# A change to a kernel

A Trainium2 kernel in raw Bass. Each change is traced through the code before it is run; then its result is given, and at the end why.

## The inputs

From the reference program:

~~~python
kernel_name = 'mk_xattn_ffn_d1_seqx_r8_d4f3e3'
~~~

The reference program's inputs, by name, type and shape:

~~~text
x: float32 [8, 56, 256]
ctx_2048: float32 [8, 1500, 256]
mask_BxS2_ik0: int32 [8, 1500]
L0_xattn_Wq: float32 [256, 256]
L0_xattn_bq: float32 [256]
L0_xattn_Wk: float32 [256, 256]
L0_xattn_bk: float32 [256]
L0_xattn_Wv: float32 [256, 256]
L0_xattn_bv: float32 [256]
L0_xattn_Wo: float32 [256, 256]
L0_xattn_bo: float32 [256]
L0_xattn_ln_gamma: float32 [256]
L0_xattn_ln_beta: float32 [256]
L0_xattn_residual_scale: float32 []
L0_ffn_gate_w: float32 [256, 64]
L0_ffn_bias: float32 [64]
L0_ffn_w_gate: float32 [64, 256, 96]
L0_ffn_w_up: float32 [64, 256, 96]
L0_ffn_w_down: float32 [64, 96, 256]
L0_ffn_ws_gate: float32 [256, 96]
L0_ffn_ws_up: float32 [256, 96]
L0_ffn_ws_down: float32 [96, 256]
~~~

## The kernel

This version passes the check below. Parts that the changes do not touch are left out, as marked.

~~~python
from contextlib import ExitStack
import concourse.bass as bass
from concourse import mybir
F32 = mybir.dt.float32
I32 = mybir.dt.int32
BF16 = mybir.dt.bfloat16
F32R = mybir.dt.float32r
ALU = mybir.AluOpType
ACT = mybir.ActivationFunctionType
AX = mybir.AxisListType
B, S, H = 8, 56, 256
NH, HD = 16, 16
T = 1500
CH = 12
PAIRS = CH // 2
TP = T // CH
TPE = TP + TP % 2
PARTS = 3
CPP = CH // PARTS
TOK = B * S
NT = 4
TT = TOK // NT
KH = 2
HPH = NH // KH
HPG = HPH // 2
GR = HPG * HD
# ... lines 27 to 36 left out
EARLY = NT - 1
LIMIT = 10000.0
# ... lines 39 to 42 left out
def build(nc, x, ctx_in, mask_in, Wq, bq, Wk, bk, Wv, bv, Wo, bo, gamma, beta, rs, gate_w, rbias,
          w_gate, w_up, w_down, ws_gate, ws_up, ws_down, out):
    with ExitStack() as st:
        def sb(name, shape, dt=F32):
            return st.enter_context(nc.sbuf_tensor(name, shape, dt))
        def sem(name):
            return st.enter_context(nc.semaphore(name))
        PS = st.enter_context(nc.psum_tensor("PS", [128, 8, 512], F32))
        ident = sb("ident", [128, 128])
        ident_b = sb("ident_b", [128, 128], BF16)
        head_mask = sb("head_mask", [128, HPG])
        before = sb("before", [TT, TT])
# ... lines 55 to 64 left out
        rs_bc = sb("rs_bc", [TT, 1])
        mask_i = sb("mask_i", [TP, B, CH], I32)
        room = sb("room", [128, PARTS * CPP * H + 3 * NH * S + 4 * NH * (HD + 1)])
        room_r = sb("room_r", [128, 2 * NT * H + 2 * NT * GE * SLOT + 4 * TOK + 8 * H], F32R)
        used = [0, 0]
        def place(parts, pattern, rounded=False, **dims):
# ... lines 71 to 75 left out
            return (room_r if rounded else room)[0:parts, at:at + size].rearrange(pattern, **dims)
# ... lines 77 to 79 left out
        p_sb = place(TP, "p (b k q) -> p b k q", b=3, k=KH, q=HPH * S)
# ... lines 81 to 89 left out
        attend = sb("attend", [TP, B, CH])
        sc_scale = sb("sc_scale", [TP, B, CH])
        sc_bias = sb("sc_bias", [TP, B, CH])
# ... lines 93 to 98 left out
        xn = sb("xn", [TT, NT, H])
        xh = sb("xh", [TT, NT, H])
        clean_a = sb("clean_a", [128, NT * H])
        clean_m = sb("clean_m", [128, NT * H], I32)
# ... lines 103 to 105 left out
        q_hi = sb("q_hi", [128, KH, TOK], F32R)
        q_lo = sb("q_lo", [128, KH, TOK], F32R)
        q_bd = place(128, "p (b l k h s) -> p b l k h s", True, b=2, l=2, k=KH, h=HPH, s=S)
# ... lines 109 to 112 left out
        o_all = sb("o_all", [128, NT, B, S])
# ... lines 114 to 116 left out
        o_tok = q_raw[0:TT].rearrange("p k t -> p (k t)")[:, 0:EARLY * NH * (HD + 1)].rearrange(
            "p (i h x) -> p i h x", i=EARLY, h=NH)
        ao = sb("ao", [TT, NT, H])
        delta = sb("delta", [TT, NT, H])
# ... lines 121 to 155 left out
        x_first_in, x_in, b_in, mask_in_s, small_in = sem("x_first_in"), sem("x_in"), sem("b_in"), sem("mask_in"), sem("small_in")
        w_in = [sem(f"w_in{w}") for w in range(4)]
        ctx_loaded = [sem(f"ctx_loaded{j}") for j in range(PARTS)]
        ew_loaded = [sem(f"ew_loaded{j}") for j in range(QUAD)]
        out_done = sem("out_done")
        pool_step, dve_step = sem("pool_step"), sem("dve_step")
        ident_ready, pads_ready, consts = sem("ident_ready"), sem("pads_ready"), sem("consts")
        var_ready, rstd_ready = sem("var_ready"), sem("rstd_ready")
        wT_psum, wT_ready, w_lo_ready = sem("wT_psum"), sem("wT_ready"), sem("w_lo_ready")
        xh_ready, xT_psum, xT_ready = sem("xh_ready"), sem("xT_psum"), sem("xT_ready")
        q_psum, q_saved, qT_ready = sem("q_psum"), sem("q_saved"), sem("qT_ready")
        q_first_ready, qbd_ready, mask_ready = sem("q_first_ready"), sem("qbd_ready"), sem("mask_ready")
        cT_psum, cT_hi_ready, cT_ready = sem("cT_psum"), sem("cT_hi_ready"), sem("cT_ready")
        k_psum, kv_psum, k_raw, k_hi_ready, kT_ready, v_ready = (sem("k_psum"), sem("kv_psum"), sem("k_raw"), sem("k_hi_ready"),
                                                         sem("kT_ready"), sem("v_ready"))
        s_psum, exp_done, p_ready, pv_done, o_saved = (sem("s_psum"), sem("exp_done"), sem("p_ready"),
# ... lines 172 to 178 stand in the diff
        xn_hi_ready, xs_ready = sem("xn_hi_ready"), sem("xs_ready")
        put_ready, putb_ready = sem("put_ready"), sem("putb_ready")
        buf_psum, buf_ready = sem("buf_psum"), sem("buf_ready")
        gu_psum, actg_ready, sw_ready, h_ready = sem("gu_psum"), sem("actg_ready"), sem("sw_ready"), sem("h_ready")
        hT_psum, hT_ready = sem("hT_psum"), sem("hT_ready")
        z_psum, z_saved, eo_ready = sem("z_psum"), sem("z_saved"), sem("eo_ready")
        combined = sem("combined")
        y_ready = sem("y_ready")
        block = st.enter_context(nc.Block())
        turned_bank = PS[:, 0, 0:KH * 2 * TP].rearrange("p (k c t) -> p k c t", k=KH, c=2)
        key_bank = PS[:, 1, 0:KH * 2 * TPE].rearrange("p (j t) -> p j t", j=KH)
        value_bank = PS[0:TP, 2, :].rearrange("p (c d) -> p c d", c=2)
        spare = PS[:, 0:3:2, :]
        first_pair = PS[:, 6:8, :]
        lower, upper = slice(0, GR), slice(GR, 2 * GR)
        def score_banks(n):
            return PS[0:TP, 3 + 2 * (n % 2):5 + 2 * (n % 2), 0:HPH * S]
        def y_bank(i):
            return PS[0:TT, i // 2, (i % 2) * H:(i % 2 + 1) * H]
        buf_banks = PS[:, 2:4, 0:2 * GE * CAP].rearrange("p k (g e s) -> p k g e s", g=2, e=GE)
        gu_bank = PS[:, 4, 0:4 * F].rearrange("p (c u f) -> p c u f", c=2, u=2)
        sw_bank = PS[:, 4, 4 * F:4 * F + 12].rearrange("p (c e w) -> p c e w", c=2, e=2)
        hT_bank = PS[0:F, 5, 0:GE * SLOT]
        def after(eng, s, value):
            if isinstance(value, int) and value <= 0:
                return
            eng.wait_ge(s, value)
        ctx_v = ctx_in.rearrange("b (p c) d -> b p c d", c=CH)
# ... lines 207 to 212 left out
        def _(sp):
            def load_ctx(b, j):
                sp.dma_start(ctx_sb[:, j], ctx_v[b, :, j * CPP:(j + 1) * CPP, :]).then_inc(ctx_loaded[j], 16)
            def load_experts(g, c):
                for u, w in enumerate((wg_v, wu_v)):
# ... lines 218 to 230 left out
            small = ((bo_bc, bo), (gamma_bc, gamma), (beta_bc, beta), (rbias_bc, rbias), (rs_bc, rs))
# ... lines 232 to 239 left out
            with sp.Fori(1, B) as b:
                for j in range(PARTS):
                    sp.wait_ge(cT_psum, b * PAIRS - PAIRS + (j + 1) * CPP // 2)
# ... lines 243 to 252 left out
        def _(pool):
            done = [0]
            def step(ins):
                done[0] += 1
                ins.then_inc(pool_step, 1)
                pool.wait_ge(pool_step, done[0])
# ... lines 259 to 264 left out
            step(nc.gpsimd.memset(head_mask[:], 1.0))
            for r, rows in enumerate((lower, upper)):
                step(nc.gpsimd.affine_select(out=head_mask[rows], in_=head_mask[rows], compare_op=ALU.is_ge, fill=0.0,
                                             base=0, pattern=[[-HD, HPG]], channel_multiplier=1))
                step(nc.gpsimd.affine_select(out=head_mask[rows], in_=head_mask[rows], compare_op=ALU.is_ge, fill=0.0,
                                             base=HD - 1, pattern=[[HD, HPG]], channel_multiplier=-1))
            nc.gpsimd.memset(v_sb[:, :, :, HD:], 1.0).then_inc(pads_ready, 1)
            def inverse_roots(i0, i1, count):
                pool.wait_ge(var_ready, count)
                nc.gpsimd.tensor_tensor(rstd[:, i0:i1], var_eps[:, i0:i1], neg_half[:, i0:i1], ALU.pow).then_inc(rstd_ready, 1)
            inverse_roots(0, 1, 1)
            pool.wait_ge(ident_ready, 1)
            nc.gpsimd.tensor_copy(ident_b[:], ident[:])
# ... lines 278 to 295 stand in the diff
            nc.gpsimd.iota(slot_no[:], pattern=[[1, SLOT]], base=0, channel_multiplier=0,
                           allow_small_or_imprecise_dtypes=True).then_inc(consts, 1)
            inverse_roots(1, NT, 2)
            pool.wait_ge(qT_ready, 2)
            pool.wait_ge(small_in, 9 * 16)
            nc.gpsimd.tensor_tensor(x_sb[:], x_sb[:], beta_bc[:].unsqueeze(1).to_broadcast([TT, NT, H]), ALU.add
                                    ).then_inc(xb_ready, 1)
# ... lines 303 to 308 stand in the diff
                pool.wait_ge(xn_hi_ready, count)
                nc.gpsimd.tensor_tensor(xn_lo[:, i0:i1], xn[:, i0:i1], xn_hi[:, i0:i1].bitcast(F32),
                                        ALU.subtract).then_inc(xs_ready, 1)
            token_rest(0, EARLY, 1)
            inverse_roots(EARLY, NT, 5)
            inverse_roots(EARLY, NT, 6)
            token_rest(EARLY, NT, 2)
            def narrow(g, c):
                pool.wait_ge(put_ready, g + 1)
                after(pool, z_psum, (g - 2) * 3 + 2)
                after(pool, gu_psum, g - 1)
                p = put[:, c % 2].bitcast(F32).rearrange("p i e s -> p i (e s)")
                nc.gpsimd.tensor_tensor(put_b[:, c % 2], p, p, ALU.mult).then_inc(putb_ready, 1)
# ... lines 322 to 327 left out
        def _(act):
# ... lines 329 to 331 left out
            act.dma_start(mask_i[:], mask_in.rearrange("b (p c) -> p b c", c=CH)).then_inc(mask_in_s, 16)
            act.wait_ge(ident_ready, 1)
            nc.scalar.activation(warm[:], ident[0:1, 0:1], ACT.Exp)
            def weight_in(w, dst):
                act.wait_ge(wT_psum, w + 1)
                nc.scalar.copy(dst, PS[:, 3 + w % 3, :].rearrange("p (k o) -> p k o", k=KH)).then_inc(wT_ready, 1)
# ... lines 338 to 341 left out
            def exp_logits(i0, i1, count):
                act.wait_ge(logit_psum, count)
                nc.scalar.activation(neg[:, i0:i1], PS[0:TT, 0, i0 * E:i1 * E].rearrange("p (i e) -> p i e", i=i1 - i0),
# ... lines 345 to 348 left out
                nc.scalar.copy(cT_hi[:, m % 2, :, :, 0:TP], turned_bank).then_inc(cT_hi_ready, 1)
            def keys_hi(n, m):
                act.wait_ge(k_raw, n + 1)
                after(act, s_psum, n * 2 - 2)
                for group, rows in enumerate((lower, upper)):
                    nc.scalar.copy(k_split[rows, m % 2, :, group], kT[rows]).then_inc(k_hi_ready, 1)
            def exps(n, b, c):
                act.wait_ge(s_psum, n + 1)
                after(act, pv_done, n - 2)
                nc.scalar.activation(p_sb[:, c % 3], score_banks(c), ACT.Exp, bias=sc_bias[:, b, c:c + 1],
                                     scale=sc_scale[:, b, c:c + 1]).then_inc(exp_done, 1)
# ... lines 360 to 369 stand in the diff
                if u == 10:
                    exp_logits(0, EARLY, 1)
            def batch(b, last, beside=nothing, before_it=0):
                for m in range(PAIRS):
                    n = b * PAIRS + m
                    exps(n * 2, b, 2 * m)
                    beside(before_it + m)
                    if m + 1 < PAIRS or not last:
                        keys_hi(n + 1, m + 1)
                    exps(n * 2 + 1, b, 2 * m + 1)
                    if m + 2 < PAIRS or not last:
# ... lines 381 to 391 left out
            batch(1, False, queries_beside, PAIRS)
# ... lines 393 to 395 left out
            batch(B - 1, True, rest_beside, PAIRS)
            def token_hi(i0, i1, count):
                act.wait_ge(xh_ready, count)
                nc.scalar.copy(xn_hi[:, i0:i1], xn[:, i0:i1]).then_inc(xn_hi_ready, 1)
            token_hi(0, EARLY, 3)
            turned_rows(EARLY, NT, spare, aoT_psum, 2, aoT_ready)
            turned_rows(EARLY, NT, spare, xT_psum, 4, xT_ready)
# ... lines 403 to 405 left out
            nc.scalar.activation(sh_g, PS[0:F, 3, 0:TOK], ACT.Silu).then_inc(shg_ready, 1)
            def group(g, c):
# ... lines 408 to 411 left out
                for p in range(2):
                    act.wait_ge(z_psum, g * 3 + p + 1)
                    nc.scalar.copy(putT[:, c % 2, p], PS[:, 6 + (3 * c + p) % 2, 0:TOK // 2].bitcast(BF16)
# ... lines 415 to 419 left out
                nc.scalar.copy(eo_hi[:, c % 2], PS[:, 6 + (3 * c + 2) % 2, :].rearrange("p (k d) -> p k d", k=2)
                               ).then_inc(z_saved, 1)
            for c in range(QUAD):
                group(c, c)
            with act.Fori(1, GROUPS // QUAD) as q:
                for c in range(QUAD):
                    group(q * QUAD + c, c)
        @block.vector
        def _(dve):
            done = [0]
            def step(ins):
                done[0] += 1
                ins.then_inc(dve_step, 1)
                dve.wait_ge(dve_step, done[0])
            def clean_bounds(dst, src, parts, cols):
                a, m = clean_a[0:parts, 0:cols], clean_m[0:parts, 0:cols]
                nc.vector.tensor_scalar(m, src, 0.0, 0.0, ALU.mult, ALU.is_equal)
                nc.vector.tensor_scalar(a, src, 0.0, LIMIT, ALU.max, ALU.min)
                step(nc.vector.tensor_scalar(dst, src, 0.0, -LIMIT, ALU.min, ALU.max))
            def clean_join(dst, src, parts, cols):
                a, m = clean_a[0:parts, 0:cols], clean_m[0:parts, 0:cols]
                step(nc.vector.tensor_tensor(dst, dst, a, ALU.add))
                step(nc.vector.copy_predicated(dst, m, src))
            def add_delta(i0, i1, count):
                for i in range(i0, i1):
                    ins = nc.vector.scalar_tensor_tensor(out=xn[:, i], in0=delta[:, i], scalar=mv[:, i, 0:1], in1=gamma_bc[:],
                                                         op0=ALU.subtract, op1=ALU.mult)
                step(ins)
                dve.wait_ge(xb_ready, 1)
                dve.wait_ge(rstd_ready, count)
                for i in range(i0, i1):
                    ins = nc.vector.scalar_tensor_tensor(out=x1[:, i], in0=xn[:, i], scalar=rstd[:, i:i + 1], in1=x_sb[:, i],
                                                         op0=ALU.mult, op1=ALU.add)
                step(ins)
            def moments(i0, i1, src):
# ... lines 455 to 460 left out
                nc.vector.tensor_scalar(var_eps[:, i0:i1], mv[:, i0:i1, 1], EPS, None, ALU.add).then_inc(var_ready, 1)
            def normalise(i0, i1, dst, src, count):
                dve.wait_ge(rstd_ready, count)
                for i in range(i0, i1):
                    ins = nc.vector.tensor_scalar(dst[:, i], src[:, i], mv[:, i, 0:1], rstd[:, i:i + 1],
                                                  ALU.subtract, ALU.mult)
# ... lines 467 to 473 left out
            normalise(0, 1, xn, x_sb, 1)
            clean_bounds(xh[:, 0], xn[:, 0], TT, H)
            clean_join(xh[:, 0], xn[:, 0], TT, H)
            nc.vector.memset(den[:], 0.0).then_inc(xh_ready, 1)
            def weight_lo(w):
                dve.wait_ge(wT_ready, w + 2)
                nc.vector.tensor_tensor(wkv_lo[:, w], PS[:, 4 + w, :].rearrange("p (k o) -> p k o", k=KH),
# ... lines 481 to 485 left out
            step(nc.vector.tensor_scalar(sc_scale[:], attend[:], 1.0 / HD ** 0.5, None, ALU.mult))
            nc.vector.tensor_scalar(sc_bias[:], attend[:], 50.0, -50.0, ALU.mult, ALU.add).then_inc(mask_ready, 1)
# ... lines 488 to 493 left out
            def keys(n, m):
                dve.wait_ge(k_psum, n + 1)
                after(dve, kT_ready, n * 2)
                nc.vector.tensor_tensor(kT[:], key_bank, bqk[:, 1].unsqueeze(2).to_broadcast([128, KH, 2 * TPE]),
                                        ALU.add).then_inc(k_raw, 1)
            def keys_lo(n, m):
                after(dve, s_psum, n * 2 - 2)
                for group, (rows, to) in enumerate(((lower, upper), (upper, lower))):
                    dve.wait_ge(k_hi_ready, n * 2 + group + 1)
                    nc.vector.tensor_tensor(k_split[to, m % 2, :, group], kT[rows], k_split[rows, m % 2, :, group].bitcast(F32),
                                            ALU.subtract).then_inc(kT_ready, 1)
            def values(n, m):
                dve.wait_ge(kv_psum, n + 1)
                after(dve, pv_done, n * 2 - 2)
                nc.vector.tensor_tensor(
                    v_pair[:, m % 2, :, :, 0:HD], value_bank.rearrange("p c (h d) -> p (c h) d", d=HD).rearrange("p (c h) d -> p c h d", c=2),
                    bv_bc[0:TP].rearrange("p (h d) -> p h d", h=NH).unsqueeze(1).to_broadcast([TP, 2, NH, HD]),
                    ALU.add).then_inc(v_ready, 1)
# ... lines 512 to 514 left out
            def sigmoids(i0, i1, count):
                n, tiles = i1 - i0, slice(i0, i1)
                dve.wait_ge(neg_ready, count)
                step(nc.vector.tensor_scalar(neg[:, tiles], neg[:, tiles], 1.0, None, ALU.add))
                step(nc.vector.reciprocal(score[:, tiles], neg[:, tiles]))
                step(nc.vector.tensor_tensor(biased[:, tiles], score[:, tiles], rbias_bc[:].unsqueeze(1).to_broadcast([TT, n, E]), ALU.add))
# ... lines 521 to 525 left out
            def pick_groups(i0, i1):
                tiles = slice(i0, i1)
                step(nc.vector.tensor_tensor(gsc[:, tiles, 0:NG], top_g[:, tiles, :, 0], top_g[:, tiles, :, 1], ALU.add))
                first_best(i0, i1, gsc, g_left, NG, TOPG)
                step(nc.vector.tensor_scalar(g_pick[:, tiles], g_left[:, tiles, 0:NG], TAKEN, None, ALU.is_equal))
                step(nc.vector.tensor_scalar(g_off[:, tiles], g_pick[:, tiles], HUGE, -HUGE, ALU.mult, ALU.add))
# ... lines 532 to 539 left out
            def route_experts(i0, i1):
                n, tiles = i1 - i0, slice(i0, i1)
                cand_g = cand[:, tiles, 0:E].rearrange("p i (k e) -> p i k e", k=NG)
                step(nc.vector.tensor_tensor(cand_g, biased[:, tiles].rearrange("p i (k e) -> p i k e", k=NG),
                                             g_pick[:, tiles].unsqueeze(3).to_broadcast([TT, n, NG, EPG]), ALU.mult))
                step(nc.vector.tensor_tensor(cand_g, cand_g, g_off[:, tiles].unsqueeze(3).to_broadcast([TT, n, NG, EPG]), ALU.add))
                first_best(i0, i1, cand, e_left, E, TOPK)
                nc.vector.tensor_scalar(pick[:, tiles], e_left[:, tiles, 0:E], TAKEN, None, ALU.is_equal).then_inc(pick_ready, 1)
            def token_weights(i0, i1, count):
# ... lines 549 to 551 left out
                step(nc.vector.tensor_tensor(wt, sc, pk, ALU.mult))
                step(nc.vector.tensor_reduce(ws, wt, AX.X, ALU.add))
                step(nc.vector.reciprocal(ws, ws))
                step(nc.vector.tensor_tensor(wt, wt, ws.unsqueeze(2).to_broadcast([TT, n, E]), ALU.mult))
                step(nc.vector.tensor_scalar(wt, wt, SCALE, None, ALU.mult))
            def weight_parts(i0, i1):
                rest, left, parts = wtok[:, i0:i1], w_rest[:, i0:i1], w3[:, i0:i1]
                for part in range(3):
                    step(nc.vector.tensor_copy(parts[:, :, :, part], rest))
                    if part < 2:
                        step(nc.vector.tensor_tensor(left, rest, parts[:, :, :, part], ALU.subtract))
                        rest = left
            def token_slots(i0, i1, count):
                dve.wait_ge(pos_psum, count)
                pos = PS[0:TT, 7 - i0 // EARLY, i0 * E:i1 * E].rearrange("p (i e) -> p i e", i=i1 - i0)
                fit, sl, pk = (t[:, i0:i1] for t in (fits, slot, pick))
                nc.vector.tensor_scalar(fit, pos, float(CAP), None, ALU.is_lt)
                step(nc.vector.tensor_scalar(sl, pos, 1.0, None, ALU.add))
                step(nc.vector.tensor_tensor(fit, fit, pk, ALU.mult))
                step(nc.vector.tensor_tensor(sl, sl, fit, ALU.mult))
                step(nc.vector.tensor_scalar(sl, sl, -1.0, None, ALU.add))
            def clean_bounds2(dst, src, parts, k, cols):
                a, m = (t[0:parts, 0:k * cols].rearrange("p (k c) -> p k c", k=k) for t in (clean_a, clean_m))
                nc.vector.tensor_scalar(m, src, 0.0, 0.0, ALU.mult, ALU.is_equal)
                nc.vector.tensor_scalar(a, src, 0.0, LIMIT, ALU.max, ALU.min)
                step(nc.vector.tensor_scalar(dst, src, 0.0, -LIMIT, ALU.min, ALU.max))
            def clean_join2(dst, src, parts, k, cols):
                a, m = (t[0:parts, 0:k * cols].rearrange("p (k c) -> p k c", k=k) for t in (clean_a, clean_m))
                step(nc.vector.tensor_tensor(dst, dst, a, ALU.add))
                step(nc.vector.copy_predicated(dst, m, src))
            def queries_saved(i0, i1, banks, count):
                dve.wait_ge(q_psum, count)
                for j in range(KH):
                    ins = nc.vector.tensor_scalar(q_raw[:, j, 0:(i1 - i0) * TT], banks[:, j, 0:(i1 - i0) * TT],
                                                  bqk[:, 0, j:j + 1], None, ALU.add).then_inc(q_saved, 1)
                dve.wait_ge(q_saved, KH * count)
            def queries_split(i0, i1):
                cols = slice(i0 * TT, i1 * TT)
                step(nc.vector.tensor_copy(q_hi[:, :, cols], qT[:, :, 0:(i1 - i0) * TT]))
                nc.vector.tensor_tensor(q_lo[:, :, cols], qT[:, :, 0:(i1 - i0) * TT], q_hi[:, :, cols].bitcast(F32),
                                        ALU.subtract).then_inc(qT_ready, 1)
            def attention_output(i0, i1, heads):
                d, r, p = (t[:, i0 * NH:i1 * NH] for t in (den, rden, psum_p))
                step(nc.vector.tensor_copy(d, heads[:, :, HD]))
                step(nc.vector.reciprocal(r, d))
                step(nc.vector.tensor_tensor(p, d, r, ALU.mult))
                step(nc.vector.scalar_tensor_tensor(out=p, in0=p, scalar=1e-8, in1=d, op0=ALU.add, op1=ALU.mult))
                step(nc.vector.reciprocal(r, p))
                nc.vector.tensor_tensor(ao[:, i0:i1].rearrange("p i (h d) -> p (i h) d", d=HD), heads[:, :, 0:HD],
                                        r.unsqueeze(2).to_broadcast([TT, (i1 - i0) * NH, HD]), ALU.mult).then_inc(ao_ready, 1)
            def delta_saved(i0, i1, count):
                dve.wait_ge(od_psum, count)
                for r in range(0, i1 - i0, 2):
                    w = min(2, i1 - i0 - r)
                    ins = nc.vector.tensor_tensor(
                        xn[:, i0 + r:i0 + r + w], spare[0:TT, r // 2, 0:w * H].rearrange("p (i d) -> p i d", i=w),
                        bo_bc[:].unsqueeze(1).to_broadcast([TT, w, H]), ALU.add).then_inc(od_saved, 1)
# ... lines 609 to 615 stand in the diff
                if u == 0:
                    dve.wait_ge(x_in, 16)
# ... lines 618 to 632 stand in the diff
                    dve.wait_ge(oT_psum, u + 1)
# ... lines 634 to 658 stand in the diff
                if u == 7:
                    moments(0, EARLY, x1)
                if u == 8:
                    normalise(0, EARLY, xn, x1, 4)
                    nc.vector.memset(den[:], 0.0).then_inc(xh_ready, 1)
                if u == 10:
# ... lines 665 to 670 stand in the diff
                    more = m + 1 < PAIRS or not last
                    clip(n * 2, 2 * m)
                    beside(before_it + m)
                    if more:
                        keys(n + 1, m + 1)
                        keys_lo(n + 1, m + 1)
                    clip(n * 2 + 1, 2 * m + 1)
                    if m + 2 < PAIRS or not last:
# ... lines 679 to 689 stand in the diff
            nc.vector.memset(PS[:, 7, 0:NT * S], 0.0)
            clean_bounds2(qT[:, :, 0:TT], q_raw[:, :, 0:TT], 128, KH, TT)
# ... lines 692 to 705 stand in the diff
            batch(0, False, queries_beside, queries_between, 0)
            batch(1, False, queries_beside, queries_between, PAIRS)
            with dve.Fori(2, B - 2) as b:
                batch(b, False)
            batch(B - 2, False, rest_beside, rest_between, 0)
            batch(B - 1, True, rest_beside, rest_between, PAIRS)
            d, n = delta[:, EARLY], xn[:, EARLY]
            dve.wait_ge(oT_psum, 3)
            attention_output(EARLY, NT, spare[0:TT, 0].rearrange("p (h x) -> p h x", x=SW))
            route_experts(0, EARLY)
            delta_saved(EARLY, NT, 2)
            dve.wait_ge(od_saved, 3)
            clean_bounds(d, n, TT, H)
            clean_join(d, n, TT, H)
            step(nc.vector.tensor_scalar(d, d, rs_bc[:, 0:1], None, ALU.mult))
            moments(EARLY, NT, delta)
            add_delta(EARLY, NT, 5)
            moments(EARLY, NT, x1)
            normalise(EARLY, NT, xn, x1, 6)
# ... lines 725 to 732 left out
            def routes(q, c):
# ... lines 734 to 736 left out
                nc.vector.tensor_tensor(
                    put[:, c % 2], slot_no[:].unsqueeze(1).unsqueeze(1).to_broadcast([TT, NT, GE, SLOT]),
                    slot[:, :, bass.ds(g * GE, GE)].unsqueeze(3).to_broadcast([TT, NT, GE, SLOT]),
                    ALU.is_equal).then_inc(put_ready, 1)
# ... lines 741 to 745 left out
            def hidden(g, c):
                dve.wait_ge(actg_ready, g + 1)
                for e in range(2):
                    r = slice(e * SLOT, (e + 1) * SLOT)
                    nc.vector.tensor_reduce(slot_w[r, c % 2], sw_bank[r, :, e, :], AX.X, ALU.add).then_inc(sw_ready, 1)
                dve.wait_ge(sw_ready, g * 2 + 2)
                after(dve, hT_psum, g - 1)
                for p in range(2):
                    nc.vector.scalar_tensor_tensor(out=h_sb[:, c % 2, p], in0=act_g[:, c % 2, p],
                                                   scalar=slot_w[:, c % 2, p:p + 1], in1=gu_bank[:, p, 1, :],
                                                   op0=ALU.mult, op1=ALU.mult).then_inc(h_ready, 1)
            def outputs_lo(g, c):
                dve.wait_ge(z_saved, g * 3 + 3)
                after(dve, combined, (g - 1) * 2)
                nc.vector.tensor_tensor(eo_lo[:, c % 2], PS[:, 6 + (3 * c + 2) % 2, :].rearrange("p (k d) -> p k d", k=2),
                                        eo_hi[:, c % 2].bitcast(F32), ALU.subtract).then_inc(eo_ready, 1)
            def quad(q, last):
                for c in range(QUAD):
                    g = q * QUAD + c
                    hidden(g, c)
                    if c % 2 == 1 and (c + 1 < QUAD or not last):
                        gathered(q, c + 1)
                        gathered(q, c + 2)
                    if c + 3 < QUAD or not last:
# ... lines 770 to 778 left out
            nc.vector.tensor_tensor(sh_h, sh_g, PS[0:F, 4, 0:TOK], ALU.mult).then_inc(shh_ready, 1)
# ... lines 780 to 787 left out
            for i in range(2):
                nc.vector.tensor_tensor(y_sb[:, 2 * i:2 * i + 2], PS[0:TT, i, :].rearrange("p (i d) -> p i d", i=2),
                                        x1[:, 2 * i:2 * i + 2], ALU.add).then_inc(y_ready, 1)
        @block.tensor
        def _(pe):
            mm, turn = nc.tensor.matmul, nc.tensor.transpose
            def turn_weight(w):
# ... lines 795 to 797 left out
                for k in range(KH):
                    for o in range(KH):
                        ins = turn(PS[:, 3 + w % 3, k * H + o * 128:k * H + o * 128 + 128],
                                   w_raw[:, w, o, k * 128:k * 128 + 128], ident[:])
                ins.then_inc(wT_psum, 1)
            def turn_rows(i0, i1, src, banks, s):
                for k in range(KH):
                    for i in range(i0, i1):
                        ins = turn(banks[:, k, (i - i0) * TT:(i - i0 + 1) * TT], src[:, i, k * 128:(k + 1) * 128],
                                   ident[0:TT, 0:TT])
                ins.then_inc(s, 1)
# ... lines 809 to 815 left out
            def turn_output(tiles):
                for r, i in enumerate(tiles):
                    for g in range(NT):
                        ins = turn(spare[0:TT, r, g * 128:(g + 1) * 128],
                                   o_all[:, g, 2 * i:2 * i + 2, :].rearrange("p b s -> p (b s)"), ident[:])
                ins.then_inc(oT_psum, 1)
            def project_output(i0, i1, count):
                pe.wait_ge(aoT_ready, KH * count)
                for i in range(i0, i1):
                    r = i - i0
                    for k in range(KH):
                        ins = mm(spare[0:TT, r // 2, (r % 2) * H:(r % 2 + 1) * H], xT[:, k, i * TT:(i + 1) * TT],
                                 wT[:, 1, k, :], start=(k == 0), stop=(k == KH - 1))
                ins.then_inc(od_psum, 1)
            def logits(i0, i1, count):
                pe.wait_ge(xT_ready, KH * count)
                for i in range(i0, i1):
                    for k in range(KH):
                        ins = mm(PS[0:TT, 0, i * E:(i + 1) * E], xT[:, k, i * TT:(i + 1) * TT], gate_sb[:, k, :],
# ... lines 835 to 846 left out
            def project_keys(n, m):
# ... lines 848 to 850 left out
                for j in range(KH):
# ... lines 852 to 854 left out
                    for t, (w, c) in enumerate(terms):
                        ins = mm(key_bank[:, j, :], w, c, start=(t == 0), stop=(t == len(terms) - 1))
                ins.then_inc(k_psum, 1)
            def project_values(n, m):
                after(pe, v_ready, n)
                for c in range(2):
# ... lines 861 to 863 left out
                    for t, (x, w) in enumerate(terms):
                        ins = mm(value_bank[:, c, :], x, w, start=(t == 0), stop=(t == len(terms) - 1))
                ins.then_inc(kv_psum, 1)
            def scores(n, c, b):
                after(pe, exp_done, n - 1)
                for j in range(KH):
                    for group in range(2):
                        heads = slice(group * HPG, (group + 1) * HPG)
                        for half in range(2):
                            ins = mm(score_banks(c)[:, j, group * HPG * S:(group + 1) * HPG * S],
                                     k_split[:, (c // 2) % 2, j, group, (c % 2) * TPE:(c % 2) * TPE + TP],
                                     q_bd[:, b % 2, half, j, heads].rearrange("p h s -> p (h s)"),
                                     start=(half == 0), stop=(half == 1))
                ins.then_inc(s_psum, 1)
            def weigh_values(n, m):
                pe.wait_ge(p_ready, n + 1)
                for h in range(NH):
                    i, g = h % NT, h // NT
                    ins = mm(PS[SW * i:SW * i + HD + 1, 7, g * S:(g + 1) * S], v_sb[:, m % 4, h, :],
                             p_sb[:, m % 3, h // HPH, (h % HPH) * S:(h % HPH + 1) * S],
                             start=(m == 0 and g == 0), stop=(m == CH - 1), skip_group_check=True)
                ins.then_inc(pv_done, 1)
# ... lines 886 to 900 stand in the diff
                    turn_output((0, 1))
# ... lines 902 to 911 stand in the diff
                    turn_rows(0, EARLY, xn, spare, xT_psum)
                if u == 10:
                    pe.wait_ge(small_in, 9 * 16)
                    logits(0, EARLY, 3)
# ... lines 916 to 933 stand in the diff
                    pe.wait_ge(kT_ready, n * 2 + 2)
                    scores(n * 2, 2 * m, b)
                    if beside is not nothing:
                        pe.wait_ge(cT_ready, min(n + 2, B * PAIRS))
                        pe.wait_ge(v_ready, n + 1)
                    beside(before_it + m)
                    if more:
# ... lines 941 to 958 stand in the diff
            pe.wait_ge(xh_ready, 1)
            turn_rows(0, 1, xh, first_pair, xT_psum)
            turned(0, 0, 0)
            queries(0, 1, first_pair, 1)
            turn_weight(2)
            pe.wait_ge(w_lo_ready, 2)
            pe.wait_ge(pads_ready, 1)
            project_keys(0, 0)
            project_values(0, 0)
            turned(1, 1, 0)
            turn_weight(3)
            pe.wait_ge(wT_ready, 4)
            batch(0, False, queries_beside, queries_saved, 0)
            batch(1, False, queries_beside, queries_saved, PAIRS)
            with pe.Fori(2, B - 2) as b:
                batch(b, False)
            batch(B - 2, False, rest_beside, rest_saved, 0)
            batch(B - 1, True, rest_beside, rest_saved, PAIRS)
# ... lines 977 to 983 stand in the diff
                for u, w in enumerate((sg_sb, su_sb)):
                    for k in range(KH):
                        ins = mm(PS[0:F, 3 + u, i0 * TT:i1 * TT], w[:, k, :], xT[:, k, i0 * TT:i1 * TT],
                                 start=(k == 0), stop=(k == KH - 1))
                ins.then_inc(sh_psum, 1)
            def positions(i0, i1, count):
                pe.wait_ge(consts, 1)
                for i in range(i0, i1):
                    for j in range(i + 1):
                        if j == i0:
                            pe.wait_ge(pick_ready, count)
                        ins = mm(PS[0:TT, 7 - i // EARLY, i * E:(i + 1) * E], before[:] if j == i else ones[:], pick[:, j, :],
# ... lines 996 to 1000 left out
            turn_rows(EARLY, NT, xn, spare, xT_psum)
# ... lines 1002 to 1004 left out
            def gather(g):
                pe.wait_ge(put_ready, g + 2)
                after(pe, buf_ready, g)
                for k in range(KH):
                    for i in range(NT):
                        for part in (xn_hi, xn_lo):
                            ins = mm(PS[:, 2 + k, 0:2 * GE * CAP], part[:, i, k:H:KH], put[:, :, i, :, 0:CAP],
# ... lines 1012 to 1029 left out
            def turn_put(g, c):
                for p in range(2):
# ... lines 1032 to 1035 left out
                    for i in range(NT):
                        ins = turn(PS[:, 6 + (3 * c + p) % 2, :].bitcast(BF16)[:, i * TT:(i + 1) * TT],
# ... lines 1038 to 1045 left out
            def down(g, c):
                pe.wait_ge(hT_ready, g + 1)
                pe.wait_ge(z_saved, g * 3 + 1)
                for e in range(GE):
                    r = SLOT * (e % 2)
                    ins = mm(PS[r:r + SLOT, 6 + (3 * c + 2) % 2, (e // 2) * H:(e // 2 + 1) * H],
# ... lines 1052 to 1054 left out
            def combine(g, c, halves=(0, 1)):
                pe.wait_ge(eo_ready, g + 1)
                for p in halves:
# ... lines 1058 to 1062 left out
            def quad(q, first, last):
                for c in range(QUAD):
# ... lines 1065 to 1067 left out
                    if c % 2 == 1 and (c + 1 < QUAD or not last):
                        gather(g + 1)
                    if c % 2 == 0 and (c > 0 or not first):
                        combine(g - 1, c + 1, (0,))
                    turn_hidden(g, c)
                    if c > 0 or not first:
# ... lines 1074 to 1091 left out
def kernel(**inputs):
# ... lines 1093 to 1103 left out
    args.append(nc.dram_tensor("out_0", (B, S, H), F32, kind="ExternalOutput").ap())
# ... lines 1105 to 1107 left out
~~~

## The check

Each version is built for the chip and then run in the instruction-level simulator with its race detector on. The run must end, and the outputs must be finite and agree with the reference within bounds. A version can fail by a data race, a semaphore race, a deadlock, NaN or inf, wrong values, a read of memory that it has not written, or a refusal by the build. The simulator fills memory that was never written with NaN and refuses most reads of bytes that still belong to an earlier tile. The race detector takes semaphore waits and drains, with what follows from them, as order. Queue order serves between TensorE's matmuls and transposes, except in the row-tile case below; on another engine it does not order a compute instruction's write after an earlier compute instruction's read, whatever the distance. It also counts as data races, when nothing orders them, two engines on one PSUM bank and 32-partition quadrant, reads included; two matmuls from different row tiles of one tiling mode into one bank and quadrant; and two Pool instructions in which different Q7 cores both read or both write the same 16 partitions, the cores being counted from each operand's start partition. A wait on an engine's compute instruction covers its earlier compute instructions. Most reads of SBUF or PSUM bytes last written under another tensor's name are refused, padding included.

## Change 1, to the kernel above

~~~diff
--- before.py
+++ after.py
@@ -172,7 +172,7 @@
                                                        sem("pv_done"), sem("o_saved"))
         oT_psum, oT_saved, ao_ready, aoT_psum, aoT_ready = (sem("oT_psum"), sem("oT_saved"), sem("ao_ready"),
                                                             sem("aoT_psum"), sem("aoT_ready"))
-        od_psum, od_saved, xb_ready = sem("od_psum"), sem("od_saved"), sem("xb_ready")
+        od_psum, od_saved, bounds_ready, xb_ready = sem("od_psum"), sem("od_saved"), sem("bounds_ready"), sem("xb_ready")
         logit_psum, neg_ready = sem("logit_psum"), sem("neg_ready")
         sh_psum, shg_ready, shh_ready = sem("sh_psum"), sem("shg_ready"), sem("shh_ready")
         pick_ready, pos_psum, w3_ready = sem("pick_ready"), sem("pos_psum"), sem("w3_ready")
@@ -278,18 +278,18 @@
             step(nc.gpsimd.memset(before[:], 1.0))
             step(nc.gpsimd.affine_select(out=before[:], in_=before[:], compare_op=ALU.is_ge, fill=0.0, base=-1,
                                          pattern=[[1, TT]], channel_multiplier=-1))
-            def place_queries(b, halves=(0, 1)):
+            def place_queries(b, halves=(0, 1), parts=4):
                 for half in halves:
                     for group, rows in enumerate((lower, upper)):
-                        for t, to in enumerate((lower, upper)):
+                        for t, to in enumerate((lower, upper)[:parts - group * 2]):
                             nc.gpsimd.tensor_tensor(
                                 q_bd[to, b % 2, half, :, group * HPG:(group + 1) * HPG],
                                 (q_hi, q_lo)[half][rows, :, bass.ds(b * S, S)].bitcast(F32).unsqueeze(2).to_broadcast([GR, KH, HPG, S]),
                                 head_mask[rows].unsqueeze(1).unsqueeze(3).to_broadcast([GR, KH, HPG, S]),
                                 ALU.mult).then_inc(qbd_ready, 1)
-                            pool.wait_ge(qbd_ready, b * 8 + half * 4 + group * 2 + t - 3)
+                            pool.wait_ge(qbd_ready, b * 8 + half * 4 + group * 2 + t - (4 if parts == 4 else 3))
             pool.wait_ge(qT_ready, 1)
-            place_queries(0, (1,))
+            place_queries(0, (1,), 3)
             place_queries(1)
             nc.gpsimd.memset(bufT[:], 0.0)
             nc.gpsimd.memset(ones[:], 1.0)
@@ -303,6 +303,11 @@
             with pool.Fori(2, B) as b:
                 pool.wait_ge(s_psum, b * CH - CH)
                 place_queries(b)
+            early_delta = xn[:, 0:EARLY].rearrange("p i d -> p (i d)")
+            pool.wait_ge(od_saved, 2)
+            nc.gpsimd.tensor_scalar(clean_a[0:TT, 0:EARLY * H], early_delta, 0.0, LIMIT, ALU.max, ALU.min).then_inc(bounds_ready, 1)
+            nc.gpsimd.tensor_scalar(delta[:, 0:EARLY].rearrange("p i d -> p (i d)"), early_delta, 0.0, -LIMIT,
+                                    ALU.min, ALU.max).then_inc(bounds_ready, 1)
             inverse_roots(0, EARLY, 3)
             inverse_roots(0, EARLY, 4)
             def token_rest(i0, i1, count):
@@ -360,10 +365,10 @@
             def nothing(u):
                 pass
             def queries_beside(u):
-                if u == 4:
+                if u == 5:
                     turned_rows(1, NT, spare, xT_psum, 2, xT_ready)
             def rest_beside(u):
-                if u == 3:
+                if u == 2:
                     turned_rows(0, EARLY, spare, aoT_psum, 1, aoT_ready)
                 if u == 9:
                     turned_rows(0, EARLY, spare, xT_psum, 3, xT_ready)
@@ -609,7 +614,7 @@
             def nothing(u):
                 pass
             def queries_beside(u):
-                if u == 5:
+                if u == 6:
                     queries_saved(1, NT, spare, 2)
             def queries_between(u):
                 later = ((flat(xh[:, 1:NT]), flat(xn[:, 1:NT])) , (qT[:, :, 0:EARLY * TT], q_raw[:, :, 0:EARLY * TT]))
@@ -618,15 +623,16 @@
                     moments(1, NT, x_sb)
                 if u == 1:
                     normalise(1, NT, xn, x_sb, 2)
+                if u == 2:
                     clean_bounds(*later[0], TT, EARLY * H)
-                if u == 2:
+                if u == 3:
                     clean_join(*later[0], TT, EARLY * H)
                     nc.vector.memset(den[:], 0.0).then_inc(xh_ready, 1)
-                if u == 5:
+                if u == 6:
                     clean_bounds2(*later[1], 128, KH, EARLY * TT)
-                if u == 6:
+                if u == 7:
                     clean_join2(*later[1], 128, KH, EARLY * TT)
-                if u == 7:
+                if u == 8:
                     queries_split(1, NT)
             def rest_beside(u):
                 if u in (0, 1):
@@ -634,25 +640,27 @@
                     for r, i in enumerate(((0, 1), (2,))[u]):
                         nc.vector.tensor_copy(o_tok[:, i], spare[0:TT, r].rearrange("p (h x) -> p h x", x=SW)[:, :, 0:HD + 1]
                                               ).then_inc(oT_saved, 1)
-                if u == 4:
+                if u == 3:
                     delta_saved(0, EARLY, 1)
                 if u == 11:
                     group_bests(0, EARLY)
             def rest_between(u):
                 d, n = flat(delta[:, 0:EARLY]), flat(xn[:, 0:EARLY])
-                if u == 1:
-                    dve.wait_ge(oT_saved, EARLY)
-                    attention_output(0, EARLY, o_tok.rearrange("p i h x -> p (i h) x"))
+                if u in (0, 1):
+                    tiles = ((0, 2), (2, EARLY))[u]
+                    dve.wait_ge(oT_saved, tiles[1])
+                    attention_output(*tiles, o_tok[:, tiles[0]:tiles[1]].rearrange("p i h x -> p (i h) x"))
                 if u == 2:
                     dve.wait_ge(small_in, 9 * 16)
                     step(nc.vector.tensor_scalar(rs_bc[:], rs_bc[:], 0.0, 0.3, ALU.max, ALU.min))
+                if u == 3:
+                    dve.wait_ge(od_saved, 2)
+                    step(nc.vector.tensor_scalar(clean_m[0:TT, 0:EARLY * H], n, 0.0, 0.0, ALU.mult, ALU.is_equal))
                 if u == 4:
-                    dve.wait_ge(od_saved, 2)
-                    clean_bounds(d, n, TT, EARLY * H)
-                    step(nc.vector.tensor_tensor(d, d, clean_a[0:TT, 0:EARLY * H], ALU.add))
+                    dve.wait_ge(bounds_ready, 2)
+                    clean_join(d, n, TT, EARLY * H)
+                    step(nc.vector.tensor_scalar(d, d, rs_bc[:, 0:1], None, ALU.mult))
                 if u == 5:
-                    step(nc.vector.copy_predicated(d, clean_m[0:TT, 0:EARLY * H], n))
-                    step(nc.vector.tensor_scalar(d, d, rs_bc[:, 0:1], None, ALU.mult))
                     moments(0, EARLY, delta)
                 if u == 6:
                     add_delta(0, EARLY, 3)
@@ -665,6 +673,10 @@
                     sigmoids(0, EARLY, 1)
                 if u == 11:
                     pick_groups(0, EARLY)
+            def save_output(b):
+                dve.wait_ge(pv_done, b * CH + CH)
+                nc.vector.tensor_copy(o_all[:, :, b, :], PS[:, 7, 0:NT * S].rearrange("p (g s) -> p g s", g=NT)
+                                      ).then_inc(o_saved, 1)
             def batch(b, last, beside=nothing, between=nothing, before_it=0):
                 for m in range(PAIRS):
                     n = b * PAIRS + m
@@ -679,11 +691,11 @@
                         context_lo(n + 2, m + 2)
                     if more:
                         values(n + 1, m + 1)
+                    if m == 0 and not (isinstance(b, int) and b == 0):
+                        save_output(b - 1)
                     between(before_it + m)
-                    if m == PAIRS - 1:
-                        dve.wait_ge(pv_done, b * CH + CH)
-                        nc.vector.tensor_copy(o_all[:, :, b, :], PS[:, 7, 0:NT * S].rearrange("p (g s) -> p g s", g=NT)
-                                              ).then_inc(o_saved, 1)
+                if last:
+                    save_output(b)
             context_lo(0, 0)
             weight_lo(1)
             queries_saved(0, 1, first_pair, 1)
@@ -692,14 +704,17 @@
             clean_join2(qT[:, :, 0:TT], q_raw[:, :, 0:TT], 128, KH, TT)
             queries_split(0, 1)
             dve.wait_ge(pads_ready, 1)
-            for group, rows in enumerate((lower, upper)):
-                for to in (lower, upper):
-                    nc.vector.tensor_tensor(
-                        q_bd[to, 0, 0, :, group * HPG:(group + 1) * HPG],
-                        q_hi[rows, :, 0:S].bitcast(F32).unsqueeze(2).to_broadcast([GR, KH, HPG, S]),
-                        head_mask[rows].unsqueeze(1).unsqueeze(3).to_broadcast([GR, KH, HPG, S]),
-                        ALU.mult).then_inc(q_first_ready, 1)
-            keys(0, 0)
+            for half, group, to in ((0, 0, lower), (0, 0, upper), (0, 1, lower), (0, 1, upper), (1, 1, upper)):
+                rows = (lower, upper)[group]
+                if half == 1:
+                    dve.wait_ge(qT_ready, 1)
+                nc.vector.tensor_tensor(
+                    q_bd[to, 0, half, :, group * HPG:(group + 1) * HPG],
+                    (q_hi, q_lo)[half][rows, :, 0:S].bitcast(F32).unsqueeze(2).to_broadcast([GR, KH, HPG, S]),
+                    head_mask[rows].unsqueeze(1).unsqueeze(3).to_broadcast([GR, KH, HPG, S]),
+                    ALU.mult).then_inc(q_first_ready, 1)
+                if (half, group, to) == (0, 1, upper):
+                    keys(0, 0)
             keys_lo(0, 0)
             values(0, 0)
             context_lo(1, 1)
@@ -886,15 +901,15 @@
             def nothing(u):
                 pass
             def queries_beside(u):
-                if u == 4:
+                if u == 5:
                     pe.wait_ge(xh_ready, 2)
                     turn_rows(1, NT, xh, spare, xT_psum)
-                if u == 5:
+                if u == 6:
                     queries(1, NT, spare, 2)
             def queries_saved(u):
-                if u == 4:
+                if u == 5:
                     pe.wait_ge(xT_ready, KH * 2)
-                if u == 5:
+                if u == 6:
                     pe.wait_ge(q_saved, 2 * KH)
             def rest_beside(u):
                 if u == 0:
@@ -902,10 +917,10 @@
                 if u == 1:
                     pe.wait_ge(o_saved, 2 * EARLY)
                     turn_output((2,))
+                if u == 2:
+                    pe.wait_ge(ao_ready, 2)
+                    turn_rows(0, EARLY, ao, spare, aoT_psum)
                 if u == 3:
-                    pe.wait_ge(ao_ready, 1)
-                    turn_rows(0, EARLY, ao, spare, aoT_psum)
-                if u == 4:
                     project_output(0, EARLY, 1)
                 if u == 9:
                     pe.wait_ge(xh_ready, 3)
@@ -916,18 +931,19 @@
             def rest_saved(u):
                 if u in (0, 1):
                     pe.wait_ge(oT_saved, u + 2)
+                if u == 2:
+                    pe.wait_ge(aoT_ready, KH * 1)
                 if u == 3:
-                    pe.wait_ge(aoT_ready, KH * 1)
-                if u == 4:
                     pe.wait_ge(od_saved, 2)
                 if u == 9:
                     pe.wait_ge(xT_ready, KH * 3)
             def batch(b, last, beside=nothing, saved=nothing, before_it=0):
-                if isinstance(b, int) and b == 0:
-                    pe.wait_ge(q_first_ready, 4)
-                    pe.wait_ge(qbd_ready, 4)
+                first = isinstance(b, int) and b == 0
+                if first:
+                    pe.wait_ge(q_first_ready, 5)
+                    pe.wait_ge(qbd_ready, 3)
                 else:
-                    pe.wait_ge(qbd_ready, b * 8 + 4)
+                    pe.wait_ge(qbd_ready, b * 8 + 3)
                 for m in range(PAIRS):
                     n = b * PAIRS + m
                     more = m + 1 < PAIRS or not last
@@ -941,18 +957,19 @@
                         project_keys(n + 1, m + 1)
                     if m == 1:
                         after(pe, o_saved, b)
-                    if m > 0:
-                        weigh_values(n * 2 - 2, 2 * m - 2)
+                    if m > 0 or not first:
+                        weigh_values(n * 2 - 2, (2 * m - 2) % CH)
                     scores(n * 2 + 1, 2 * m + 1, b)
-                    if m > 0:
-                        weigh_values(n * 2 - 1, 2 * m - 1)
+                    if m > 0 or not first:
+                        weigh_values(n * 2 - 1, (2 * m - 1) % CH)
                     saved(before_it + m)
                     if m + 2 < PAIRS or not last:
                         turned(n + 2, (m + 2) % PAIRS, b + (m + 2) // PAIRS)
                     if more:
                         project_values(n + 1, m + 1)
-                for c in range(CH - 2, CH):
-                    weigh_values(b * CH + c, c)
+                if last:
+                    for c in range(CH - 2, CH):
+                        weigh_values(b * CH + c, c)
             pe.wait_ge(ident_ready, 1)
             turn_weight(0)
             turn_weight(1)
@@ -977,7 +994,7 @@
             pe.wait_ge(neg_ready, 1)
             pe.wait_ge(o_saved, B)
             turn_output((EARLY,))
-            pe.wait_ge(ao_ready, 2)
+            pe.wait_ge(ao_ready, 3)
             turn_rows(EARLY, NT, ao, spare, aoT_psum)
             project_output(EARLY, NT, 2)
             def shared(i0, i1):
~~~

### Trace

1. The diff, in order.
 - Semaphore `bounds_ready` is added.
 - `place_queries` gains `parts`, and its own waits on `qbd_ready` shift. Batch 0's low half now has three Pool instructions.
 - Pool takes two `tensor_scalar` ops: xn to clean_a, and xn to delta.
 - ACT moves its turns to u=5 and u=2.
 - DVE moves the queries work to u=2,3,6,7,8. It splits `attention_output` into two calls and moves the mask to u=3 and the join to u=4.
 - `save_output` moves to m=0 of the next batch.
 - DVE writes a fifth part of q_bd.
 - PE shifts the same u values and waits, `qbd_ready` becomes b*8+3, and the last two `weigh_values` of a batch move into the next one.
 - The tail waits for `ao_ready` 3.

2. `qbd_ready` counts. With b=0, half=1, parts=3, group 0 takes `[:3]`, both targets, and group 1 takes `[:1]`, lower only. The waits are 4+0-3=1, 2, 3, matching three increments. For b=1, parts=4, they run from 8-4=4 to 11. For b=2 they are 12 to 19, and for b=7 they end at 59. PE waits 3, 11, 19 and 59, exactly the final counts. Each Pool instruction is waited for before the next, so Q7 cores with differing start partitions cannot overlap.

3. Is q_bd for batch 0 complete? Half 0 has four DVE writes. Half 1 has Pool's (g0 lower, g0 upper, g1 lower) and DVE's (g1, upper). All eight are present and disjoint. DVE reads q_lo after `dve.wait_ge(qT_ready, 1)`, whose increment sits on the q_lo write. head_mask is ordered by `pads_ready`. Both inputs start at partition 64, the same quadrant, so the hang that the Trainium skill describes on its VectorE page does not arise. PE waits `q_first_ready` 5. The fifth write follows `keys(0, 0)`, which needs `k_psum` 1, and PE's `project_keys(0, 0)` precedes the batch. There is no cycle.

4. Does Pool overwrite q_bd[0] for b=2 too early? `s_psum` b*CH-CH = 12 means all of batch 0's scores are finished, and PE had waited on both producers before them. Ordered.

5. Deferred `weigh_values`. At batch 1, m=0, n=6: `weigh_values(10, 10)`, `scores(13, ...)`, `weigh_values(11, 11)`. Slots are p_sb 10%3=1 and 11%3=2, and v_sb 10%4=2 and 3, the same as written by chunks 10 and 11. Batch 0 runs 0..9 in itself. Batches in the Fori take the previous two at m=0. Batch 7 runs two extra at its end, giving 96 in all, and `pv_done` is in sequence.

6. Could the exps or values now wait for ever or overwrite? ACT `exps(12)` needs `pv_done` 10, which PE reached in batch 0, m=5. `exps(13)` needs 11, given by `weigh_values(10)`, which PE issues before `scores(13)` and which needs only `p_ready` 11. DVE `values(7, 1)` needs `pv_done` 12, given by `weigh_values(11)` with `p_ready` 12 from the former batch's clips. PE's `project_values(7)` needs `v_ready` 7, from `values(6)` at u=5. This is the same pattern as a middle trip.

7. Bank 7. `save_output(b - 1)` waits `pv_done` b*CH: 12 for b=1, 84 for b=7. The next write to bank 7 is `weigh_values(b*12, 0)` at m=1, behind `after(pe, o_saved, b)`. DVE increments `o_saved` to b at m=0, and at that point needs nothing from PE's m=1. So no accumulation start precedes the read, and the two engines never share the bank. After batch 7, `save_output(7)` gives `o_saved` 8, which the tail waits for.

8. Output tiles. At u=0 (batch 6, m=0) PE turns tiles 0 and 1, batches 0 to 3. `turn_output((0, 1))` follows `if u == 0:` with no wait of its own. Is it ordered? PE waited `o_saved` 5 in batch 5, m=1, so batches 0..4 are saved. DVE writes batch 5's columns at u=0, which are disjoint. At u=1, `o_saved` 6 is wanted. `save_output(5)` runs in DVE's u=0, whose predecessors need only PE's u=0. It holds.

9. Attention output. u=0 waits `oT_saved` 2 and handles tiles 0:2. u=1 waits 3 and handles 2:3. `oT_saved` rises by 2 and then by 1. den, rden and psum_p slices 0:32 and 32:48 are disjoint, so the unstepped final multiply conflicts with nothing. `ao_ready` is 1, 2, then 3 in the tail. PE waits 2 at u=2 and 3 in the tail.

10. The chain at u=2 and 3. PE turns ao into spare after `cT_ready` and `v_ready`; ACT copies at u=2; PE waits `aoT_ready` 2 in `rest_saved(2)` before `turned` reuses bank 0. At u=3 `project_output` runs, DVE `delta_saved` gives `od_saved` 2, and PE waits 2. The three engines' u values agree.

11. Pool's new work. It sits after the loop, whose last wait on `s_psum` is 72 (batch 5), then `od_saved` 2 from u=3. Last readers of clean_a were DVE's `clean_join2` at u=7 of the queries phase, stepped before `od_saved`. Operands are all SBUF fp32, TT=112 partitions from 0 in both instructions, so the Q7 cores match. In `rest_between` at u=3, after its wait on `od_saved` 2, DVE only reads xn and writes clean_m. At u=4 it waits `bounds_ready` 2, then adds clean_a and copies under clean_m. `add_delta` overwrites xn at u=6, after both Pool reads are covered. The values are those of `clean_bounds`. The scaling now follows the join at u=4, after rs_bc was clamped at u=2, and `moments` reads delta at u=5. `inverse_roots(0, EARLY, 3)` comes after in Pool's queue and before `add_delta(0, EARLY, 3)`.

12. Queries phase. DVE: normalise u=1, bounds u=2, join and `xh_ready` 2 at u=3. Nothing printed touches clean_a between. PE turns at u=5; ACT copies at u=5; PE waits `xT_ready` 4. At u=6 (batch 1, m=0) PE issues `queries` into banks 0 and 2; DVE reads them in `queries_saved`, `q_saved` 4, and PE waits `2 * KH` = 4. Bounds u=6, join u=7, split u=8 gives `qT_ready` 2 in batch 1, before PE's batch 2 wait of 19. Pool's path needs that and `s_psum` 12 only. The split writes columns from 112, while `place_queries(1)` reads 56..111.

13. The left-out bodies of `clip`, `context_lo` and `moments` are not altered. The riskiest new access is the next batch's start in bank 7 against the late `save_output`, closed by `after(pe, o_saved, b)` at m=1. Next is the Pool/DVE split of xn, clean_a and delta, closed by `dve.wait_ge(bounds_ready, 2)`. No fault was found, so the forecast is a pass.

Verdict before the run: it passes the check (chance of passing: 88 in 100).

### Result

The version passed the check.

## Why change 1 passed

A near version failed with a data race:

~~~text
RaceCondition: Single-core race (core 0)
READ(q_lo) without proper synchronization with prior op WRITE(q_lo) which is DVE instruction #29, but this READ is only synchronized with DVE instructions through #28.
Prior Instruction I-1262 : DVE TensorTensor wait:S[dve_step]>=13 out=[dt.float32r@q_lo_set:[[896, 128], [448, 2], [1, 112]]] in=[dt.float32@qT_set:[[896, 128], [448, 2], [1, 112]], dt.float32@q_hi_set:[[896, 128], [448, 2], [1, 112]]] op=AluOpType.subtract  update:S[qT_ready]++1
[cut]
~~~

From that version to this one:

~~~diff
--- before.py
+++ after.py
@@ -707,4 +707,6 @@
             for half, group, to in ((0, 0, lower), (0, 0, upper), (0, 1, lower), (0, 1, upper), (1, 1, upper)):
                 rows = (lower, upper)[group]
+                if half == 1:
+                    dve.wait_ge(qT_ready, 1)
                 nc.vector.tensor_tensor(
                     q_bd[to, 0, half, :, group * HPG:(group + 1) * HPG],
~~~

The place most easily broken is the new fifth write of batch 0's `q_bd`. This change moves it from Pool to DVE, and it reads `q_lo`. `queries_split(0, 1)` writes `q_lo` with `.then_inc(qT_ready, 1)`, and DVE does not wait there. Pool had its own `pool.wait_ge(qT_ready, 1)`; on DVE the line that keeps the read right is `dve.wait_ge(qT_ready, 1)` under `if half == 1:`.

The near version lacks only those two lines. Its message names a READ of `q_lo` against the DVE subtract that updates `qT_ready`, #29, with order known only through #28. The reader is likely the (1, 1, upper) `tensor_tensor`, since it is the only moved read of `q_lo`. The other four parts read `q_hi`, written under `step`, so they were already ordered. `keys(0, 0)` sits between, but it waits on `k_psum`, which gives no order after the subtract.

The deciding rule is in the message: a DVE read needs synchronisation with an earlier DVE write. The VectorE skill page agrees that the drain does not make a same-engine read-after-write safe, though it measured that one intervening DVE op removes the stale read.

The `qbd_ready` counts also match: 3 for batch 0, then b*8+3, ending at 59.

On a chip. No chip run of this version is shown, and a pass in the simulator leaves that open.

The trace in hindsight. The forecast was right. Step 3 decided it: it closed the `q_lo` read with `dve.wait_ge(qT_ready, 1)`, the very line that the near version lacks. Step 13 ranks bank 7 and the xn split as riskiest and leaves that read out, though step 3 had closed it.

Step 12 is false in "Pool's path needs that and `s_psum` 12 only": before its loop Pool also waits `var_ready` 2, through `inverse_roots(1, NT, 2)`, and `small_in` 9*16 = 144. The conclusion stands.

The pass settles, for the simulator, the deferred `weigh_values`, the late `save_output` and the DVE to Pool split. Step 13 notes that the bodies of `clip` and `context_lo` are left out.

To carry over. When a product moves from one engine to another, list every operand it reads and find a wait on the new engine for each producer, even where the producer runs on that same engine and its increment was meant for others.
